# A change to a kernel

A Trainium2 kernel in raw Bass. Each change is traced through the code before it is run; then its result is given, and at the end why.

## The inputs

From the reference program:

~~~python
kernel_name = 'mk_perceiver_d1_seqx_r2_0fbcc1'
~~~

The reference program's inputs, by name, type and shape:

~~~text
x: float32 [1, 256, 512]
ctx_1024: float32 [1, 25088, 512]
L0_xattn_Wk: float32 [512, 512]
L0_xattn_Wv: float32 [512, 512]
L0_xattn_bv: float32 [512]
L0_xattn_Wq: float32 [512, 512]
L0_xattn_bq: float32 [512]
L0_xattn_Wo: float32 [512, 512]
L0_xattn_bo: float32 [512]
L0_attn_W1: float32 [512, 512]
L0_attn_W2: float32 [512, 512]
L0_attn_bias: float32 [512]
L0_attn_embeddings_table: float32 [21, 512]
L0_ffn_router_w: float32 [8, 512]
L0_ffn_expert_bias: float32 [8]
L0_ffn_w1: float32 [8, 1024, 512]
L0_ffn_w3: float32 [8, 1024, 512]
L0_ffn_w2: float32 [8, 512, 1024]
L0_ffn_sw1: float32 [2, 1024, 512]
L0_ffn_sw3: float32 [2, 1024, 512]
L0_ffn_sw2: float32 [2, 512, 1024]
~~~

## The kernel

This version passes the check below. Parts that the changes do not touch are left out, as marked.

~~~python
from contextlib import ExitStack
import math
import concourse.bass as bass
from concourse import mybir
P = 128
F32 = mybir.dt.float32
F16 = mybir.dt.float16
U32 = mybir.dt.uint32
ALU = mybir.AluOpType
ACT = mybir.ActivationFunctionType
AX = mybir.AxisListType
D = 512
DC = D // P
TOK = 256
TB = TOK // P
KEYS = 25088
KT = 7
GK = KT * P
NG = KEYS // GK
HALF = GK // 2
PAIRS = 4
TAPS = 21
SPLIT_TAP = 6
PE_TAPS = [(3, j) for j in range(1, TAPS)] + [(2, j) for j in range(SPLIT_TAP, TAPS)]
NE = 8
NS = 2
NX = NS + NE
ND = NS + 3
NC = NX - ND
HID = 1024
HB = HID // P
HH = HID // 2
PIECE = 2048
PIECES = 3 * 4096 // PIECE
SC = 1.0 / math.sqrt(D)
LN_P = 12 * math.log(2.0)
WSC = 64.0
EPS = 1e-5
def need(eng, sem, count):
    if not (isinstance(count, int) and count <= 0):
        eng.wait_ge(sem, count)
def perceiver_kernel(nc, x, ctx_nat, ctx_t, wmats, bq, bv, bo, bias, table, router, ebias, wexp, out):
    with ExitStack() as keep:
        def sb(name, shape, dt, stack=keep):
            return stack.enter_context(nc.sbuf_tensor(name, shape, dt))
        def sem(name):
            return keep.enter_context(nc.semaphore(name))
# ... lines 48 to 50 left out
        bo_b = sb("bo_b", [P, D], F32, mid_rows)
        bias_b = sb("bias_b", [P, D], F32, mid_rows)
        mid_rows.close()
        wraw5 = sb("wraw5", [P, PIECE], F32)
        acc = sb("acc", [P, TB, D], F32)
        ebias_b = sb("ebias_b", [P, NE], F32)
        bq_sb = sb("bq_sb", [P, DC], F32)
        bv_sb = sb("bv_sb", [P, DC], F32)
        table_sb = sb("table_sb", [P, DC, TAPS], F32)
        router_sb = sb("router_sb", [P, DC, NE], F32)
# ... lines 61 to 97 left out
        wts = sb("wts", [P, 4, DC, D], F32, old)
# ... lines 99 to 115 left out
        rawN = sb("rawN", [P, 2, KT, D], F32, att)
# ... lines 117 to 123 left out
        qTh = sb("qTh", [P, DC, TOK], F16, att)
        qTl = sb("qTl", [P, DC, TOK], F16, att)
# ... lines 126 to 148 left out
        sil = sb("sil", [P, 2, TOK], F32)
        hf = sb("hf", [P, 2, TOK], F32)
        hh = sb("hh", [P, 4, TOK], F16)
        hl = sb("hl", [P, 4, TOK], F16)
        mid_end = sb("mid_end", [P, 2 * (TAPS - 1) * DC // 2], F32)
        wl = sb("wl", [P, 2, PIECES, PIECE], F16)
        xn = prob[:, :, 0:D]
        x_sb = rawN[:, 1, 4:6, :]
        xnT = rawN[:, 1, 0:2, :].rearrange("p a (b t) -> p (a b) t", t=TOK)
        qpT = rawN[:, 1, 2:4, :].rearrange("p a (b t) -> p (a b) t", t=TOK)
        ps = keep.enter_context(nc.psum_tensor("ps", [P, 8, 512], F32))
        psS = ps[:, 0:4, :]
        psT = ps[:, 4:6, :]
        psO = ps[:, 6:8, :]
        def cols(bank):
            return ps[:, bank:bank + 2, :].rearrange("p a (b t) -> p (a b) t", t=TOK)
        def square(m):
            parts = wts[:, m].rearrange("p c n -> p (c n)").bitcast(F16).rearrange("p (s c n) -> p s c n", s=2, n=D)
            return parts[:, 0], parts[:, 1]
        landing = [wraw[:, k] for k in range(4)] + [wraw4[:], wraw5[:]]
        def w13(t, par, m):
            return t[:, par, 2 * m:2 * m + 2, :].rearrange("p a (c h) -> p (a c) h", h=HID)
        def w2(t, par):
            return t[:, par, 4:6, :].rearrange("p a (c n) -> p (a c) n", n=D)
        s_x = [sem(f"s_x{b}") for b in range(TB)]
        s_wq = sem("s_wq")
        s_wk = sem("s_wk")
        s_small = sem("s_small")
# ... lines 177 to 197 left out
        s_std = sem("s_std")
        s_norm = sem("s_norm")
        s_pe = sem("s_pe")
        s_ev = sem("s_ev")
        s_eva = sem("s_eva")
        s_res = sem("s_res")
        s_diag = sem("s_diag")
        s_xh = sem("s_xh")
        s_xl = sem("s_xl")
        s_qh = sem("s_qh")
        s_ql = sem("s_ql")
        s_hiT = sem("s_hiT")
        s_loT = sem("s_loT")
        s_hiN = sem("s_hiN")
        s_loN = sem("s_loN")
        s_S = sem("s_S")
        s_cm = sem("s_cm")
        s_mx = sem("s_mx")
        s_ref = sem("s_ref")
# ... lines 217 to 264 left out
        PAIR_TILES = [(0, 2), (2, 4), (4, 6), (6, 7)]
        tok_view = lambda a: a.rearrange("o (b p) d -> p (o b) d", p=P)
        H_DONE = 1 + 2 * (TAPS - 1) + SPLIT_TAP
        block = keep.enter_context(nc.Block())
        @block.sync
        def _(sp):
            for b in range(TB):
                sp.dma_start(x_sb[:, b], tok_view(x)[:, b]).then_inc(s_x[b], 16)
            sp.dma_start(wts[:, 0], wmats[0]).then_inc(s_wq, 16)
            sp.dma_start(wts[:, 1], wmats[1]).then_inc(s_wk, 16)
            small = [(bq_sb[:], bq), (bv_sb[:], bv), (table_sb[:], table), (router_sb[:], router),
                     (bo_b[:], bo.partition_broadcast(P)), (bias_b[:], bias.partition_broadcast(P)),
                     (ebias_b[:], ebias.partition_broadcast(P))]
            for dst, src in small:
                sp.dma_start(dst, src).then_inc(s_small, 16)
            def load_t(g, slot):
                sp.dma_start(rawT[:, slot], ctx_t[g]).then_inc(s_rawT[slot], 16)
            def load_n(g, slot):
                sp.dma_start(rawN[:, slot], ctx_nat[g]).then_inc(s_rawN[slot], 16)
            def split_t(count):
                sp.wait_ge(s_hiT, 4 * count)
                sp.wait_ge(s_loT, 4 * count)
            def split_n(count):
                sp.wait_ge(s_hiN, 4 * count)
                sp.wait_ge(s_loN, 4 * count)
            load_t(0, 0)
            load_t(1, 1)
            load_n(0, 0)
            split_t(1)
            load_t(2, 0)
            sp.wait_ge(s_qh, 2)
            sp.wait_ge(s_ql, 2)
            sp.wait_ge(s_res, TB)
            load_n(1, 1)
            split_t(2)
            load_t(3, 1)
            split_n(1)
            load_n(2, 0)
            def load_square(m):
                if m > 0:
                    sp.wait_ge(s_sql, m)
                sp.dma_start(land[:], wmats[2 + m]).then_inc(s_land, 16)
            load_square(0)
            def pair(i):
                split_t(2 * i - 1)
                load_t(2 * i, 0)
                split_n(2 * i - 2)
                load_n(2 * i - 1, 1)
                split_t(2 * i)
                load_t(2 * i + 1, 1)
                split_n(2 * i - 1)
                load_n(2 * i, 0)
# ... lines 317 to 323 left out
            def load_piece(expert, k):
                sp.dma_start(landing[k], wexp[expert, :, k * PIECE:(k + 1) * PIECE]).then_inc(s_wraw[k], 16)
# ... lines 326 to 398 left out
        def _(act):
            def root(m):
                act.wait_ge(s_var, m + 1)
                nc.scalar.activation(std[:, m % TB:m % TB + 1], var_e[:, m % TB:m % TB + 1], ACT.Sqrt)\
                    .then_inc(s_std, 1)
            def hi_t(g, par, c):
                nc.scalar.activation(cTh[:, par, c], rawT[:, par, c], ACT.Copy).then_inc(s_hiT, 1)
            def hi_n(par, j):
                a, b = PAIR_TILES[j]
                nc.scalar.activation(cNh[:, par, a:b], rawN[:, par, a:b], ACT.Copy).then_inc(s_hiN, 1)
            def landed(sems, g, par):
                act.wait_ge(sems[par], (g - par) * 8 + 16)
            def exponentials(par, b):
                nc.scalar.activation(prob[:, b].rearrange("p (h k) -> p h k", h=2), psS[:, 2 * b:2 * b + 2, 0:HALF],
                                     ACT.Exp, bias=nb[:, par, b:b + 1], scale=SC,
                                     accum_out=rs[:, par, b:b + 1]).then_inc(s_exp, 1)
            def softmax(n, par):
                act.wait_ge(s_ref, 2 * n + 2)
                need(act, s_acc, 2 * n - 2)
                nc.scalar.activation(alpha[:, par, :], dm[:, par, :], ACT.Exp, scale=SC).then_inc(s_alpha, 1)
                need(act, s_T, PAIRS * n)
                for b in range(TB):
                    exponentials(par, b)
            def prob_hi(g, j):
                a, b = PAIR_TILES[j]
                act.wait_ge(s_T, PAIRS * g + j + 1)
                nc.scalar.activation(pTh[:, a:b], psT[:, j % 2, 0:(b - a) * TOK].rearrange("p (a t) -> p a t", t=TOK),
                                     ACT.Copy).then_inc(s_pth, 1)
            root(0)
            root(1)
            act.wait_ge(s_pe, 2)
            nc.scalar.activation(xnT[:, 2:4], cols(4)[:, 2:4], ACT.Copy).then_inc(s_eva, 1)
            act.wait_ge(s_small, 16 * 7)
            act.wait_ge(s_pe, 4)
            for c in (2, 3):
                last = nc.scalar.activation(qpT[:, c], cols(6)[:, c], ACT.Identity, bias=bq_sb[:, c:c + 1])
            last.then_inc(s_eva, 1)
            landed(s_rawT, 0, 0)
            for c in range(DC):
                hi_t(0, 0, c)
            for h in range(2):
                act.wait_ge(s_pe, 5 + h)
                nc.scalar.activation(qTh[:, 2 * h:2 * h + 2], cols(4)[:, 2 * h:2 * h + 2], ACT.Copy).then_inc(s_qh, 1)
            landed(s_rawT, 1, 1)
            for c in range(DC):
                hi_t(1, 1, c)
            landed(s_rawN, 0, 0)
            for j in range(PAIRS):
                hi_n(0, j)
            for b in range(TB):
                act.wait_ge(s_ref0, b + 1)
                exponentials(0, b)
            act.wait_ge(s_ref, 2)
            nc.scalar.activation(alpha[:, 0, :], dm[:, 0, :], ACT.Exp, scale=SC).then_inc(s_alpha, 1)
            def square_hi(m):
                if m < 2:
                    act.wait_ge(s_pe, 6)
                act.wait_ge(s_land, 16 * m + 16)
                nc.scalar.activation(square(m)[0], land[:], ACT.Copy, scale=WSC).then_inc(s_sqh, 1)
            def step(g, par, more_t=True, more=True):
                need(act, s_PV, 2 * g)
                for j in (0, 1):
                    prob_hi(g, j)
                if more_t:
                    landed(s_rawT, g + 2, par)
                    act.wait_ge(s_S, 2 * g + 2)
                    for c in range(DC):
                        hi_t(g + 2, par, c)
                for j in (2, 3):
                    prob_hi(g, j)
                if more:
                    landed(s_rawN, g + 1, 1 - par)
                    for j in (0, 1):
                        hi_n(1 - par, j)
                    softmax(g + 1, 1 - par)
                    for j in (2, 3):
                        hi_n(1 - par, j)
# ... lines 476 to 487 left out
            def split_hi(e, par, k):
                act.wait_ge(s_wraw[k], 16 * e + 16)
                nc.scalar.activation(wh[:, par, k], landing[k], ACT.Copy, scale=WSC).then_inc(s_whi, 1)
            act.wait_ge(s_PV, 2 * NG)
            split_hi(0, 0, 0)
            for h in range(2):
                act.wait_ge(s_pe, 7 + h)
                nc.scalar.activation(t1h[:, 2 * h:2 * h + 2], cols(0)[:, 2 * h:2 * h + 2], ACT.Copy).then_inc(s_eva, 1)
            split_hi(0, 0, 1)
            split_hi(0, 0, 2)
            for c in range(DC):
                act.wait_ge(s_pe, 9 + c // 2)
                nc.scalar.activation(xph[:, c, TAPS - 1:], cols(2)[:, c], ACT.Identity, bias=bv_sb[:, c:c + 1],
                                     scale=1.0 / WSC).then_inc(s_zh, 1)
            split_hi(0, 0, 3)
            root(2)
            root(3)
            act.wait_ge(s_pe, 14)
            nc.scalar.activation(xph[:, 2:4, TAPS - 1:], cols(0)[:, 2:4], ACT.Copy).then_inc(s_xph, 1)
            nc.scalar.activation(xpad[:, 2:4, TAPS - 1:], cols(0)[:, 2:4], ACT.Copy).then_inc(s_x3, 1)
            act.wait_ge(s_ev, 7)
            nc.scalar.activation(xph[:, 0:2, TAPS - 1:], xpad[:, 0:2, TAPS - 1:], ACT.Copy).then_inc(s_xph, 1)
            for c in (0, 1):
                act.wait_ge(s_zero, 1 + 2 * (TAPS - 2) + c + 1)
                nc.scalar.activation(t1h[:, c], t1[:, c], ACT.Copy).then_inc(s_hth, 1)
            act.wait_ge(s_pe, 15)
            nc.scalar.activation(t1[:, 3], ps[:, 6, 0:TOK], ACT.Copy, scale=1.0 / WSC).then_inc(s_x3, 1)
            act.wait_ge(s_x3, 2)
            nc.scalar.activation(t1h[:, 3], t1[:, 3], ACT.Copy).then_inc(s_hth, 1)
            act.wait_ge(s_zero, H_DONE)
            nc.scalar.activation(t1h[:, 2], t1[:, 2], ACT.Copy).then_inc(s_hth, 1)
            root(4)
            root(5)
            for h in range(2):
                act.wait_ge(s_pe, 19 + h)
                nc.scalar.activation(xTh[:, 2 * h:2 * h + 2], cols(6)[:, 2 * h:2 * h + 2], ACT.Copy).then_inc(s_xh, 1)
            split_hi(0, 0, 4)
            split_hi(0, 0, 5)
            def silu(i, slot):
                act.wait_ge(s_H, i + 1)
                need(act, s_h, i - 1)
                nc.scalar.activation(sil[:, slot % 2], ps[:, slot, 0:TOK], ACT.Silu, scale=1.0 / WSC).then_inc(s_sil, 1)
            def hidden_hi(i, slot):
                act.wait_ge(s_h, i + 1)
                need(act, s_h2, i - 3)
                nc.scalar.activation(hh[:, slot], hf[:, slot % 2], ACT.Copy).then_inc(s_hh, 1)
            def gathered_rows(r, bank_h, bank_l):
                act.wait_ge(s_xg, r + 1)
                nc.scalar.activation(xgh[:], ps[:, bank_h, :].rearrange("p (c t) -> p c t", t=P), ACT.Copy)\
                    .then_inc(s_xgh, 1)
                nc.scalar.activation(xgl[:], ps[:, bank_l, :].rearrange("p (c t) -> p c t", t=P), ACT.Copy)\
                    .then_inc(s_xgl, 1)
# ... lines 540 to 561 left out
                def half(h):
                    act.wait_ge(s_c1, 2 * r + h + 1)
                    need(act, s_cp, 2 * (r - 1) + h + 1)
                    nc.scalar.activation(csil[:, h], ps[:, 2 * h, :], ACT.Silu, scale=1.0 / WSC).then_inc(s_csil, 1)
                def hidden(h):
                    act.wait_ge(s_cT, 2 * r + h + 1)
                    nc.scalar.activation(chh[:, 4 * h:4 * h + 4], ps[:, 4 + h, :].rearrange("p (c t) -> p c t", t=P),
                                         ACT.Copy).then_inc(s_chh, 1)
                def split(k):
                    if r < NC - 1:
                        split_hi(e + 1, 1 - par, k)
# ... lines 573 to 593 left out
        def _(dve):
            V = nc.vector
            steps = [0]
            def done(ins):
                steps[0] += 1
                ins.then_inc(s_dve, 1)
                dve.wait_ge(s_dve, steps[0])
            def norm(m, src, dst, make):
                made = [0] * TB
                for b in range(TB):
                    if m == 0:
                        make(b)
                    else:
                        make(b).then_inc(s_dve, 1)
                        steps[0] += 1
                        made[b] = steps[0]
                    if b == 0:
                        need(dve, s_dve, made[0])
                        V.bn_stats(stats[:, 0], src[:, 0]).then_inc(s_stats, 1)
                dve.wait_ge(s_stats, m + 1)
                V.bn_aggr(mv[:, 0], stats[:, 0]).then_inc(s_mean, 1)
                need(dve, s_dve, made[1])
                V.bn_stats(stats[:, 1], src[:, 1]).then_inc(s_stats, 1)
                dve.wait_ge(s_mean, m + 1)
                V.tensor_scalar(var_e[:, 0:1], mv[:, 0, 1:2], EPS, None, ALU.add).then_inc(s_var, 1)
                dve.wait_ge(s_stats, m + 2)
                V.bn_aggr(mv[:, 1], stats[:, 1]).then_inc(s_mean, 1)
                dve.wait_ge(s_mean, m + 2)
                V.tensor_scalar(var_e[:, 1:2], mv[:, 1, 1:2], EPS, None, ALU.add).then_inc(s_var, 1)
                for b in range(TB):
                    dve.wait_ge(s_std, m + b + 1)
                    done(V.reciprocal(rstd[:, b:b + 1], std[:, b:b + 1]))
                    V.tensor_scalar(dst[:, b], src[:, b], mv[:, b, 0:1], rstd[:, b:b + 1],
                                    ALU.subtract, ALU.mult).then_inc(s_norm, 1)
            def lo_t(g, par, c):
                dve.wait_ge(s_hiT, 4 * g + c + 1)
                V.tensor_tensor(cTl[:, par, c], rawT[:, par, c], cTh[:, par, c], ALU.subtract).then_inc(s_loT, 1)
            def lo_n(g, par, j):
                a, b = PAIR_TILES[j]
                dve.wait_ge(s_hiN, 4 * g + j + 1)
                V.tensor_tensor(cNl[:, par, a:b], rawN[:, par, a:b], cNh[:, par, a:b], ALU.subtract).then_inc(s_loN, 1)
            def reference_max(n, par):
                for b in range(TB):
                    dve.wait_ge(s_S, 2 * n + b + 1)
                    V.tensor_reduce(cm[:, b:b + 1], psS[:, 2 * b:2 * b + 2, 0:HALF], AX.XY, ALU.max).then_inc(s_cm, 1)
                dve.wait_ge(s_cm, 2 * n + 2)
                V.tensor_tensor(mx[:, par], mx[:, 1 - par], cm[:], ALU.max).then_inc(s_mx, 1)
                dve.wait_ge(s_mx, n)
                V.tensor_scalar(nb[:, par], mx[:, par], -SC, LN_P, ALU.mult, ALU.add).then_inc(s_ref, 1)
                V.tensor_tensor(dm[:, par], mx[:, 1 - par], mx[:, par], ALU.subtract).then_inc(s_ref, 1)
            def prob_lo(g, j):
                a, b = PAIR_TILES[j]
                dve.wait_ge(s_pth, PAIRS * g + j + 1)
                V.tensor_tensor(pTl[:, a:b], psT[:, j % 2, 0:(b - a) * TOK].rearrange("p (a t) -> p a t", t=TOK),
                                pTh[:, a:b], ALU.subtract).then_inc(s_ptl, 1)
            def accumulate(g, par, final=False):
                dve.wait_ge(s_exp, 2 * g + 2)
                dve.wait_ge(s_alpha, g + 1)
                need(dve, s_den, 2 * g)
                for b in range(TB):
                    V.scalar_tensor_tensor(den[:, b:b + 1], den[:, b:b + 1], alpha[:, par, b:b + 1],
                                           rs[:, par, b:b + 1], ALU.mult, ALU.add).then_inc(s_den, 1)
                if final:
                    dve.wait_ge(s_den, 2 * NG)
                    done(V.reciprocal(rden[:], den[:]))
                need(dve, s_acc, 2 * g)
                for b in range(TB):
                    dve.wait_ge(s_PV, 2 * g + b + 1)
                    V.scalar_tensor_tensor(acc[:, b], acc[:, b], alpha[:, par, b:b + 1], psO[:, b],
                                           ALU.mult, ALU.add).then_inc(s_acc, 1)
                    if final:
                        dve.wait_ge(s_acc, 2 * g + b + 1)
                        V.tensor_scalar(acc[:, b], acc[:, b], rden[:, b:b + 1], None, ALU.mult).then_inc(s_ev, 1)
            V.memset(mx[:], -1e30).then_inc(s_init, 1)
            V.memset(den[:], 0.0).then_inc(s_init, 1)
            V.memset(acc[:], 0.0).then_inc(s_init, 1)
            norm(0, x_sb, xn, lambda b: dve.wait_ge(s_x[b], 16))
            dve.wait_ge(s_pe, 1)
            V.tensor_copy(xnT[:, 0:2], cols(4)[:, 0:2]).then_inc(s_ev, 1)
            dve.wait_ge(s_small, 16 * 7)
            dve.wait_ge(s_pe, 3)
            for c in (0, 1):
                last = V.tensor_scalar(qpT[:, c], cols(6)[:, c], bq_sb[:, c:c + 1], None, ALU.add)
            last.then_inc(s_ev, 1)
            for c in range(DC):
                lo_t(0, 0, c)
            for h in range(2):
                dve.wait_ge(s_qh, h + 1)
                V.tensor_tensor(qTl[:, 2 * h:2 * h + 2], cols(4)[:, 2 * h:2 * h + 2], qTh[:, 2 * h:2 * h + 2],
                                ALU.subtract).then_inc(s_ql, 1)
            for c in range(DC):
                lo_t(1, 1, c)
            dve.wait_ge(s_init, 3)
            for b in range(TB):
                dve.wait_ge(s_S, b + 1)
                V.tensor_reduce(cm[:, b:b + 1], psS[:, 2 * b:2 * b + 2, 0:HALF], AX.XY, ALU.max).then_inc(s_cm, 1)
                dve.wait_ge(s_cm, b + 1)
                done(V.tensor_tensor(mx[:, 0, b:b + 1], mx[:, 1, b:b + 1], cm[:, b:b + 1], ALU.max))
                V.tensor_scalar(nb[:, 0, b:b + 1], mx[:, 0, b:b + 1], -SC, LN_P, ALU.mult, ALU.add).then_inc(s_ref0, 1)
            V.tensor_tensor(dm[:, 0], mx[:, 1], mx[:, 0], ALU.subtract).then_inc(s_ref, 2)
            for j in range(PAIRS):
                lo_n(0, 0, j)
            def step(g, par, more_t=True, more=True):
                for j in (0, 1):
                    prob_lo(g, j)
                if more_t:
                    for c in (0, 1, 2):
                        lo_t(g + 2, par, c)
                for j in (2, 3):
                    prob_lo(g, j)
                if more_t:
                    lo_t(g + 2, par, 3)
                if more:
                    reference_max(g + 1, 1 - par)
                    for j in range(PAIRS):
                        lo_n(g + 1, 1 - par, j)
                accumulate(g, par, final=not more)
            def square_lo(m):
                dve.wait_ge(s_sqh, m + 1)
                hi, lo = square(m)
                V.scalar_tensor_tensor(lo.rearrange("p c n -> p (c n)"), land[:].rearrange("p c n -> p (c n)"), WSC,
                                       hi.rearrange("p c n -> p (c n)"), ALU.mult, ALU.subtract).then_inc(s_sql, 1)
            step(0, 0)
            square_lo(0)
# ... lines 718 to 727 left out
            def split_lo(e, par, k, a=0, b=PIECE):
                n = PIECES * e + k
                dve.wait_ge(s_whi, n + 1)
                last = V.scalar_tensor_tensor(wl[:, par, k, a:b], landing[k][:, a:b], WSC, wh[:, par, k, a:b],
                                              ALU.mult, ALU.subtract)
                if b == PIECE:
                    last.then_inc(s_wlo, 1)
            dve.wait_ge(s_PV, 2 * NG)
            V.memset(xpad[:, :, 0:TAPS - 1], 0.0)
            V.memset(xph[:, :, 0:TAPS - 1], 0.0)
            V.memset(xpl[:, :, 0:TAPS - 1], 0.0).then_inc(s_zero, 1)
            for h in range(2):
                dve.wait_ge(s_eva, 3 + h)
                V.tensor_tensor(t1l[:, 2 * h:2 * h + 2], cols(0)[:, 2 * h:2 * h + 2], t1h[:, 2 * h:2 * h + 2],
                                ALU.subtract).then_inc(s_ev, 1)
            for k in range(2):
                split_lo(0, 0, k)
            for c in range(DC):
                dve.wait_ge(s_zh, 2 * (c // 2) + 2)
                V.tensor_scalar(t2[:, c], cols(2)[:, c], 1.0 / WSC, bv_sb[:, c:c + 1], ALU.mult, ALU.add)\
                    .then_inc(s_x3d, 1)
                if c % 2 == 1:
                    dve.wait_ge(s_x3d, c + 1)
                    V.tensor_tensor(xpl[:, c - 1:c + 1, TAPS - 1:], t2[:, c - 1:c + 1], xph[:, c - 1:c + 1, TAPS - 1:],
                                    ALU.subtract).then_inc(s_zl, 1)
            split_lo(0, 0, 2)
            dve.wait_ge(s_res, TB)
            def attended(b):
                dve.wait_ge(s_pe, 11 + b)
                return V.scalar_tensor_tensor(x1[:, b], ps[:, 4 + b, :], 1.0 / WSC, x1[:, b], ALU.mult, ALU.add)
            norm(TB, x1, acc, attended)
            dve.wait_ge(s_pe, 13)
            V.tensor_copy(xpad[:, 0:2, TAPS - 1:], cols(0)[:, 0:2]).then_inc(s_ev, 1)
            dve.wait_ge(s_ev, 7)
            dve.wait_ge(s_x3, 1)
            dve.wait_ge(s_zero, 1)
            order_dve = [(c, j) for j in range(1, TAPS) for c in (0, 1)]
            order_dve += [(2, j) for j in range(1, TAPS) if (2, j) not in PE_TAPS]
            step_of = {}
            for n, (c, j) in enumerate(order_dve):
                src = xpad[:, c, TAPS - 1 - j:TAPS - 1 - j + TOK]
                tap = table_sb[:, c, j:j + 1]
                if j == 1:
# ... lines 771 to 775 left out
                step_of[c] = n + 2
            dve.wait_ge(s_pe, 16)
            dve.wait_ge(s_zero, step_of[2])
            V.scalar_tensor_tensor(t1[:, 2], ps[:, 7, 0:TOK], 1.0 / WSC, t1[:, 2], ALU.mult, ALU.add)\
                .then_inc(s_zero, 1)
            dve.wait_ge(s_hth, 4)
            V.tensor_tensor(t1l[:, 2], t1[:, 2], t1h[:, 2], ALU.subtract).then_inc(s_ht2, 1)
            dve.wait_ge(s_res, 2 * TB)
            def mixed(b):
                dve.wait_ge(s_pe, 17 + b)
                return V.scalar_tensor_tensor(macc[:, b], ps[:, 2 + b, :], 1.0 / WSC, x1[:, b], ALU.mult, ALU.add)
            norm(2 * TB, macc, acc, mixed)
# ... lines 788 to 825 left out
            def route_order():
                dve.wait_ge(s_load, 1)
                done(V.tensor_copy(load[:], ps[:, 6, 0:NE]))
                done(V.max(load_top[:], load[:]))
                V.max_index(order[:], load_top[:], load[:]).then_inc(s_order, 1)
                dve.wait_ge(s_order, 1)
                done(V.tensor_copy(order_f[:], order[:]))
                for b in range(TB):
                    for r in range(NE):
                        last = V.scalar_tensor_tensor(picked[:, b, r], iota8[:], order_f[:, r:r + 1], cbase[:, b],
                                                      ALU.is_equal, ALU.mult, accum_out=comb[:, b, NS + r:NS + r + 1])
                done(last)
            def route_mine():
                V.tensor_scalar(mine16[:], comb[:, :, ND:NX], 0.0, None, ALU.is_gt).then_inc(s_mine, 1)
                V.tensor_scalar(mine[:], comb[:, :, ND:NX], 0.0, None, ALU.is_gt).then_inc(s_mine, 1)
                dve.wait_ge(s_mine, 2)
                done(V.tensor_scalar(comb[:, :, ND:NX], comb[:, :, ND:NX], WSC, None, ALU.mult))
            def route_places():
                dve.wait_ge(s_slot, 1)
                done(V.tensor_copy(slot[:], ps[:, 6, 0:TB * NC].rearrange("p (b r) -> p b r", r=NC)))
                dve.wait_ge(s_iota, 3)
                for r in range(NC):
                    for b in range(TB):
                        last = V.tensor_scalar(place[:, r, b], iota_s[:], slot[:, b, r:r + 1], mine[:, b, r:r + 1],
                                               ALU.is_equal, ALU.mult)
                last.then_inc(s_place, 1)
            def route_places_t():
                dve.wait_ge(s_placeT, 1)
                V.tensor_copy(placeT[:, 0:4], ps[:, 6, :].bitcast(F16).rearrange("p (r t) -> p r t", t=TOK))\
                    .then_inc(s_placed, 1)
                V.tensor_copy(placeT[:, 4], ps[:, 7, 0:TOK // 2].bitcast(F16)).then_inc(s_placed, 1)
            def rows_lo():
                dve.wait_ge(s_xnh, 1)
                V.tensor_tensor(xnl[:], acc[:], xnh[:], ALU.subtract).then_inc(s_xnl, 1)
            routing = {(0, 1): route_top, (0, 2): route_weights, (0, 3): rows_lo, (0, 6): route_order,
                       (0, 7): route_mine, (1, 4): route_places, (2, 4): route_places_t}
            def product(i, slot):
                dve.wait_ge(s_sil, i + 1)
                need(dve, s_hl, i - 1)
                V.tensor_tensor(hf[:, slot % 2], sil[:, slot % 2], ps[:, slot, TOK:2 * TOK], ALU.mult)\
                    .then_inc(s_h, 1)
            def hidden_lo(i, slot):
                dve.wait_ge(s_hh, i + 1)
                V.tensor_tensor(hl[:, slot], hf[:, slot % 2], hh[:, slot], ALU.subtract).then_inc(s_hl, 1)
# ... lines 870 to 898 left out
            def gathered(r):
                e, par = ND + r, (ND + r) % 2
                def half(h):
                    dve.wait_ge(s_csil, 2 * r + h + 1)
                    need(dve, s_cT, 2 * (r - 1) + h + 1)
                    V.tensor_tensor(ch[:, h], csil[:, h], ps[:, 2 * h + 1, :], ALU.mult).then_inc(s_cp, 1)
                def hidden(h):
                    dve.wait_ge(s_chh, 2 * r + h + 1)
                    V.tensor_tensor(chl[:, 4 * h:4 * h + 4], ps[:, 4 + h, :].rearrange("p (c t) -> p c t", t=P),
                                    chh[:, 4 * h:4 * h + 4], ALU.subtract).then_inc(s_chl, 1)
                def split(k, a=0, b=PIECE):
                    if r < NC - 1:
                        split_lo(e + 1, 1 - par, k, a, b)
# ... lines 912 to 926 left out
                dve.wait_ge(s_yh, r + 1)
                V.scalar_tensor_tensor(yl[:], ps[:, 6, :], 1.0 / WSC, yh[:], ALU.mult, ALU.subtract).then_inc(s_yl, 1)
            for r in range(NC):
                gathered(r)
            combine(NX - 1)
        @block.tensor
        def _(pe):
            mm = nc.tensor.matmul
            def transpose_rows(bank, src, sem, count):
                for b in range(TB):
                    pe.wait_ge(sem, count + b + 1)
                    for c in range(DC):
                        last = nc.tensor.transpose(cols(bank)[:, c, b * P:(b + 1) * P], src[:, b, c * P:(c + 1) * P],
                                                   ident[:])
                        if b == TB - 1 and c % 2 == 1:
                            last.then_inc(s_pe, 1)
            def project_t(bank, w, src):
                for o, cs in ((0, (0, 1)), (2, (0, 1)), (0, (2, 3)), (1, range(DC)), (2, (2, 3)), (3, range(DC))):
                    for c in cs:
                        if o == 0 and c % 2 == 0:
                            pe.wait_ge(s_ev if c == 0 else s_eva, w + 1)
                        last = mm(cols(bank)[:, o], wts[:, w, c, o * P:(o + 1) * P], src[:, c],
                                  start=(c == 0), stop=(c == DC - 1))
                    if o % 2 == 1:
                        last.then_inc(s_pe, 1)
            def scores(n, par, b, first=False):
                for q, k in ((qTh, cTh), (qTh, cTl), (qTl, cTh)):
                    for c in range(DC):
                        if first and k is cTh and c % 2 == 0:
                            pe.wait_ge(s_qh if q is qTh else s_ql, c // 2 + 1)
                        for h in range(2):
                            last = mm(psS[:, 2 * b + h, 0:HALF], q[:, c, b * P:(b + 1) * P],
                                      k[:, par, c, h * HALF:(h + 1) * HALF],
                                      start=(c == 0 and q is qTh and k is cTh), stop=(c == DC - 1 and q is qTl))
                last.then_inc(s_S, 1)
            def transposes(g, j):
                a, b = PAIR_TILES[j]
                for t in range(a, b):
                    for q in range(TB):
                        last = nc.tensor.transpose(psT[:, j % 2, (t - a) * TOK + q * P:(t - a) * TOK + (q + 1) * P],
                                                   prob[:, q, t * P:(t + 1) * P], ident[:])
                last.then_inc(s_T, 1)
            def keep_warm(count, bank):
                for _ in range(count):
                    mm(ps[:, bank, 0:P], ident[:], ident[:], start=True, stop=True)
            pe.wait_ge(s_ident, 2)
            keep_warm(11, 0)
            transpose_rows(4, xn, s_norm, 0)
            pe.wait_ge(s_wq, 16)
            project_t(6, 0, xnT)
            pe.wait_ge(s_wk, 16)
            project_t(4, 1, qpT)
            pe.wait_ge(s_hiT, 4)
            pe.wait_ge(s_loT, 4)
            for b in range(TB):
                scores(0, 0, b, first=(b == 0))
            keep_warm(8, 4)
            def step(g, par, more=True):
                pe.wait_ge(s_exp, 2 * g + 2)
                need(pe, s_ptl, PAIRS * g)
                for j in (0, 1):
                    transposes(g, j)
                if more:
                    pe.wait_ge(s_hiT, 4 * g + 8)
                    pe.wait_ge(s_loT, 4 * g + 8)
                    scores(g + 1, 1 - par, 0)
                for j in (2, 3):
                    pe.wait_ge(s_ptl, PAIRS * g + j - 1)
                    transposes(g, j)
                if more:
                    scores(g + 1, 1 - par, 1)
                pe.wait_ge(s_hiN, 4 * g + 4)
                pe.wait_ge(s_loN, 4 * g + 4)
                need(pe, s_acc, 2 * g)
                for b in range(TB):
                    for t in range(KT):
                        if b == 0 and t % 2 == 0:
                            pe.wait_ge(s_pth, PAIRS * g + t // 2 + 1)
                            pe.wait_ge(s_ptl, PAIRS * g + t // 2 + 1)
                        for p, k in ((pTh, cNh), (pTh, cNl), (pTl, cNh)):
                            last = mm(psO[:, b, :], p[:, t, b * P:(b + 1) * P], k[:, par, t],
                                      start=(t == 0 and p is pTh and k is cNh), stop=(t == KT - 1 and p is pTl))
                    last.then_inc(s_PV, 1)
            step(0, 0)
            with pe.Fori(0, (NG - 4) // 2) as i:
                step(2 * i + 1, 1)
                step(2 * i + 2, 0)
            step(NG - 3, 1)
            step(NG - 2, 0)
            step(NG - 1, 1, more=False)
            transpose_rows(0, acc, s_ev, 2)
            def parts(out, lhs, rhs, first, final):
                mm(out, lhs[0], rhs[0], start=first, stop=False)
                mm(out, lhs[0], rhs[1], start=False, stop=False)
                return mm(out, lhs[1], rhs[0], start=False, stop=final)
            pe.wait_ge(s_sql, 4)
            sq = [square(m) for m in range(4)]
            for o in range(DC):
                for w, x16 in ((0, t1h), (1, t1h), (0, t1l)):
                    for c in range(DC):
                        if o == 0 and w == 0 and c % 2 == 0:
                            if x16 is t1h:
                                pe.wait_ge(s_eva, 3 + c // 2)
                            else:
                                pe.wait_ge(s_ev, 5 + c // 2)
                        last = mm(cols(2)[:, o], sq[0][w][:, c, o * P:(o + 1) * P], x16[:, c],
                                  start=(c == 0 and w == 0 and x16 is t1h), stop=(c == DC - 1 and x16 is t1l))
                if o % 2 == 1:
                    last.then_inc(s_pe, 1)
            def rows(pair, c, b, pad=0):
                return [t[:, c, pad + b * P:pad + (b + 1) * P] for t in pair]
            def of(m, c):
                return [w[:, c] for w in sq[m]]
            def hi_rows(bank, b, pair, m, c, pad, first):
                for p in range(2):
                    mm(ps[:, bank, :], rows(pair, c, b, pad)[0], of(m, c)[p], start=(first and p == 0), stop=False)
            def lo_rows(bank, b, pair, m, c, pad, final):
                return mm(ps[:, bank, :], rows(pair, c, b, pad)[1], of(m, c)[0], start=False, stop=final)
            for c in range(DC):
# ... lines 1046 to 1049 left out
            for c in range(DC):
                pe.wait_ge(s_zl, c // 2 + 1)
                last = lo_rows(4, 0, (xph, xpl), 1, c, TAPS - 1, c == DC - 1)
            last.then_inc(s_pe, 1)
            for c in range(2, DC):
                hi_rows(5, 1, (xph, xpl), 1, c, TAPS - 1, False)
# ... lines 1056 to 1073 left out
            for n, (c, j) in enumerate(PE_TAPS):
# ... lines 1075 to 1078 left out
                if final:
                    last.then_inc(s_pe, 1)
            def chunk(b, c):
                if c < 2:
                    pe.wait_ge(s_hth, c + 1)
                    pe.wait_ge(s_htl, c + 1)
                elif c == 3:
                    pe.wait_ge(s_hth, 3)
                    pe.wait_ge(s_htl, 3)
                else:
                    pe.wait_ge(s_hth, 4)
                    pe.wait_ge(s_ht2, 1)
                return parts(ps[:, 2 + b, :], rows((t1h, t1l), c, b), of(3, c), False, c == 2)
            for b, c in ((0, 0), (0, 1), (0, 3), (1, 0), (1, 1)):
                chunk(b, c)
            chunk(0, 2).then_inc(s_pe, 1)
            chunk(1, 3)
            chunk(1, 2).then_inc(s_pe, 1)
            keep_warm(6, 5)
            transpose_rows(6, acc, s_norm, 2 * TB)
            def router_logits():
                pe.wait_ge(s_ev, 8)
                for b in range(TB):
                    for c in range(DC):
                        last = mm(ps[:, 6, NE * b:NE * b + NE], t2[:, c, b * P:(b + 1) * P], router_sb[:, c],
                                  start=(c == 0), stop=(c == DC - 1))
                last.then_inc(s_pe, 1)
            def first(e, par, b):
                i = HB * e + b
                if b == 0:
                    pe.wait_ge(s_whi, PIECES * e + 4)
                    pe.wait_ge(s_wlo, PIECES * e + 4)
                need(pe, s_h, i - 3)
                for m in range(2):
                    for w, xt in ((wh, xTh), (wl, xTh), (wh, xTl)):
                        for c in range(DC):
                            if i == 0 and m == 0 and w is wh and c % 2 == 0:
                                pe.wait_ge(s_xh if xt is xTh else s_xl, c // 2 + 1)
                            last = mm(ps[:, b % 4, m * TOK:(m + 1) * TOK], w13(w, par, m)[:, c, b * P:(b + 1) * P],
                                      xt[:, c], start=(c == 0 and w is wh and xt is xTh),
# ... lines 1119 to 1135 left out
            def count_rows():
                pe.wait_ge(s_chosen, 1)
                pe.wait_ge(s_iota, 6)
                for b in range(TB):
                    last = mm(ps[:, 6, 0:NE], ones16[:], chosen16[:, b], start=(b == 0), stop=(b == TB - 1))
                last.then_inc(s_load, 1)
            def number_rows():
                pe.wait_ge(s_mine, 1)
                mm(ps[:, 6, 0:NC], before16[:], mine16[:, 0], start=True, stop=True)
                mm(ps[:, 6, NC:2 * NC], ones16[:], mine16[:, 0], start=True, stop=False)
                mm(ps[:, 6, NC:2 * NC], before16[:], mine16[:, 1], start=False, stop=True).then_inc(s_slot, 1)
            def turn_places():
                pe.wait_ge(s_place, 1)
                for r in range(NC):
                    for b in range(TB):
                        o = ((r % 4) * TB + b) * P
                        last = nc.tensor.transpose(ps[:, 6 + r // 4, :].bitcast(F16)[:, o:o + P], place[:, r, b],
                                                   ident16[:])
                last.then_inc(s_placeT, 1)
            def gather(r, bank_h, bank_l):
                for bank, rows in ((bank_h, xnh), (bank_l, xnl)):
                    for c in range(DC):
                        for b in range(TB):
                            last = mm(ps[:, bank, c * P:(c + 1) * P], rows[:, b, c * P:(c + 1) * P], place[:, r, b],
                                      start=(b == 0), stop=(b == TB - 1))
                last.then_inc(s_xg, 1)
            def first_gather():
                pe.wait_ge(s_xnl, 1)
                pe.wait_ge(s_placed, 2)
                gather(0, 6, 7)
            routing = {(0, 4): count_rows, (1, 2): number_rows, (2, 2): turn_places, (ND - 1, 5): first_gather}
            def expert(e, par):
                for b in range(2, HB + 2):
                    if b < HB:
                        first(e, par, b)
                    elif e < ND - 1:
                        first(e + 1, 1 - par, b - HB)
                    if (e, b) in routing:
                        routing[e, b]()
                    second(e, par, b - 2)
            def scatter(r):
                pe.wait_ge(s_yh, r + 1)
                for b in range(TB):
                    mm(ps[:, 7 - b, :], placeT[:, r, b * P:(b + 1) * P], yh[:], start=True, stop=False)
                    if b == 0:
                        pe.wait_ge(s_yl, r + 1)
                    mm(ps[:, 7 - b, :], placeT[:, r, b * P:(b + 1) * P], yl[:], start=False, stop=True)\
                        .then_inc(s_cs, 1)
            def gathered(r):
                e, par = ND + r, (ND + r) % 2
                def matrix(m, h):
                    for w, xt in ((wh, xgh), (wl, xgh), (wh, xgl)):
                        if xt is xgl:
                            pe.wait_ge(s_xgl, r + 1)
                        for c in range(DC):
                            last = mm(ps[:, 2 * h + m, :], xt[:, c], w13(w, par, m)[:, c, h * HH:(h + 1) * HH],
                                      start=(c == 0 and w is wh and xt is xgh), stop=(c == DC - 1 and xt is xgl))
                    return last
                def turn(h):
                    pe.wait_ge(s_cp, 2 * r + h + 1)
                    for c in range(4):
                        last = nc.tensor.transpose(ps[:, 4 + h, c * P:(c + 1) * P], ch[:, h, c * P:(c + 1) * P],
                                                   ident[:])
                    last.then_inc(s_cT, 1)
                def output(h):
                    pe.wait_ge(s_chh, 2 * r + h + 1)
                    for hd, w in ((chh, wh), (chh, wl), (chl, wh)):
                        if hd is chl:
                            pe.wait_ge(s_chl, 2 * r + h + 1)
                        for b in range(4 * h, 4 * h + 4):
                            last = mm(ps[:, 6, :], hd[:, b], w2(w, par)[:, b],
                                      start=(b == 0 and hd is chh and w is wh), stop=(b == HB - 1 and hd is chl))
                    return last
# ... lines 1209 to 1240 left out
def kernel(**inputs):
# ... lines 1242 to 1245 left out
    def chunks(w):
        return w.reshape(DC, P, -1).transpose(1, 0, 2)
    def piece(w):
        return w.reshape(-1, P, w.shape[1]).transpose(1, 0, 2).reshape(P, -1)
# ... lines 1250 to 1270 left out
    for name, v in arrays.items():
        ins[f"{name}_dram"] = np.ascontiguousarray(v)
        args.append(nc.dram_tensor(f"{name}_dram", v.shape, mybir.dt.from_np(v.dtype), kind="ExternalInput").ap())
    args.append(nc.dram_tensor("out_dram", a["x"].shape, F32, kind="ExternalOutput").ap())
# ... lines 1275 to 1278 left out
~~~

## The check

Each version is built for the chip and then run in the instruction-level simulator with its race detector on. The run must end, and the outputs must be finite and agree with the reference within bounds. A version can fail by a data race, a semaphore race, a deadlock, NaN or inf, wrong values, a read of memory that it has not written, or a refusal by the build. The simulator fills memory that was never written with NaN and refuses most reads of bytes that still belong to an earlier tile. The race detector takes semaphore waits and drains, with what follows from them, as order. Queue order serves between TensorE's matmuls and transposes, except in the row-tile case below; on another engine it does not order a compute instruction's write after an earlier compute instruction's read, whatever the distance. It also counts as data races, when nothing orders them, two engines on one PSUM bank and 32-partition quadrant, reads included; two matmuls from different row tiles of one tiling mode into one bank and quadrant; and two Pool instructions in which different Q7 cores both read or both write the same 16 partitions, the cores being counted from each operand's start partition. A wait on an engine's compute instruction covers its earlier compute instructions. Most reads of SBUF or PSUM bytes last written under another tensor's name are refused, padding included.

## Change 1, to the kernel above

~~~diff
--- before.py
+++ after.py
@@ -155,7 +155,8 @@
         xn = prob[:, :, 0:D]
         x_sb = rawN[:, 1, 4:6, :]
         xnT = rawN[:, 1, 0:2, :].rearrange("p a (b t) -> p (a b) t", t=TOK)
-        qpT = rawN[:, 1, 2:4, :].rearrange("p a (b t) -> p (a b) t", t=TOK)
+        qp16 = rawN[:, 1, 2:4, :].rearrange("p a n -> p (a n)").bitcast(F16).rearrange("p (s c t) -> p s c t", s=2, t=TOK)
+        qph, qpl = qp16[:, 0], qp16[:, 1]
         ps = keep.enter_context(nc.psum_tensor("ps", [P, 8, 512], F32))
         psS = ps[:, 0:4, :]
         psT = ps[:, 4:6, :]
@@ -204,6 +205,10 @@
         s_diag = sem("s_diag")
         s_xh = sem("s_xh")
         s_xl = sem("s_xl")
+        s_wkh = sem("s_wkh")
+        s_wkl = sem("s_wkl")
+        s_qph = sem("s_qph")
+        s_qpl = sem("s_qpl")
         s_qh = sem("s_qh")
         s_ql = sem("s_ql")
         s_hiT = sem("s_hiT")
@@ -272,11 +277,6 @@
                 sp.dma_start(x_sb[:, b], tok_view(x)[:, b]).then_inc(s_x[b], 16)
             sp.dma_start(wts[:, 0], wmats[0]).then_inc(s_wq, 16)
             sp.dma_start(wts[:, 1], wmats[1]).then_inc(s_wk, 16)
-            small = [(bq_sb[:], bq), (bv_sb[:], bv), (table_sb[:], table), (router_sb[:], router),
-                     (bo_b[:], bo.partition_broadcast(P)), (bias_b[:], bias.partition_broadcast(P)),
-                     (ebias_b[:], ebias.partition_broadcast(P))]
-            for dst, src in small:
-                sp.dma_start(dst, src).then_inc(s_small, 16)
             def load_t(g, slot):
                 sp.dma_start(rawT[:, slot], ctx_t[g]).then_inc(s_rawT[slot], 16)
             def load_n(g, slot):
@@ -288,6 +288,11 @@
                 sp.wait_ge(s_hiN, 4 * count)
                 sp.wait_ge(s_loN, 4 * count)
             load_t(0, 0)
+            small = [(bq_sb[:], bq), (bv_sb[:], bv), (table_sb[:], table), (router_sb[:], router),
+                     (bo_b[:], bo.partition_broadcast(P)), (bias_b[:], bias.partition_broadcast(P)),
+                     (ebias_b[:], ebias.partition_broadcast(P))]
+            for dst, src in small:
+                sp.dma_start(dst, src).then_inc(s_small, 16)
             load_t(1, 1)
             load_n(0, 0)
             split_t(1)
@@ -428,17 +433,23 @@
             root(1)
             act.wait_ge(s_pe, 2)
             nc.scalar.activation(xnT[:, 2:4], cols(4)[:, 2:4], ACT.Copy).then_inc(s_eva, 1)
+            act.wait_ge(s_wk, 16)
+            for h in range(2):
+                nc.scalar.activation(square(2)[0][:, 2 * h:2 * h + 2], wts[:, 1, 2 * h:2 * h + 2], ACT.Copy, scale=WSC)\
+                    .then_inc(s_wkh, 1)
             act.wait_ge(s_small, 16 * 7)
-            act.wait_ge(s_pe, 4)
-            for c in (2, 3):
-                last = nc.scalar.activation(qpT[:, c], cols(6)[:, c], ACT.Identity, bias=bq_sb[:, c:c + 1])
-            last.then_inc(s_eva, 1)
             landed(s_rawT, 0, 0)
-            for c in range(DC):
-                hi_t(0, 0, c)
+            for h in range(2):
+                act.wait_ge(s_pe, 3 + h)
+                for c in (2 * h, 2 * h + 1):
+                    nc.scalar.activation(qph[:, c], cols(6)[:, c], ACT.Identity, bias=bq_sb[:, c:c + 1])\
+                        .then_inc(s_qph, 1)
+                for c in (2 * h, 2 * h + 1):
+                    hi_t(0, 0, c)
             for h in range(2):
                 act.wait_ge(s_pe, 5 + h)
-                nc.scalar.activation(qTh[:, 2 * h:2 * h + 2], cols(4)[:, 2 * h:2 * h + 2], ACT.Copy).then_inc(s_qh, 1)
+                nc.scalar.activation(qTh[:, 2 * h:2 * h + 2], cols(4)[:, 2 * h:2 * h + 2], ACT.Copy, scale=1.0 / WSC)\
+                    .then_inc(s_qh, 1)
             landed(s_rawT, 1, 1)
             for c in range(DC):
                 hi_t(1, 1, c)
@@ -505,7 +516,7 @@
             act.wait_ge(s_pe, 14)
             nc.scalar.activation(xph[:, 2:4, TAPS - 1:], cols(0)[:, 2:4], ACT.Copy).then_inc(s_xph, 1)
             nc.scalar.activation(xpad[:, 2:4, TAPS - 1:], cols(0)[:, 2:4], ACT.Copy).then_inc(s_x3, 1)
-            act.wait_ge(s_ev, 7)
+            act.wait_ge(s_ev, 6)
             nc.scalar.activation(xph[:, 0:2, TAPS - 1:], xpad[:, 0:2, TAPS - 1:], ACT.Copy).then_inc(s_xph, 1)
             for c in (0, 1):
                 act.wait_ge(s_zero, 1 + 2 * (TAPS - 2) + c + 1)
@@ -670,17 +681,22 @@
             norm(0, x_sb, xn, lambda b: dve.wait_ge(s_x[b], 16))
             dve.wait_ge(s_pe, 1)
             V.tensor_copy(xnT[:, 0:2], cols(4)[:, 0:2]).then_inc(s_ev, 1)
+            for h in range(2):
+                dve.wait_ge(s_wkh, h + 1)
+                V.scalar_tensor_tensor(square(2)[1][:, 2 * h:2 * h + 2], wts[:, 1, 2 * h:2 * h + 2], WSC,
+                                       square(2)[0][:, 2 * h:2 * h + 2], ALU.mult, ALU.subtract).then_inc(s_wkl, 1)
             dve.wait_ge(s_small, 16 * 7)
-            dve.wait_ge(s_pe, 3)
-            for c in (0, 1):
-                last = V.tensor_scalar(qpT[:, c], cols(6)[:, c], bq_sb[:, c:c + 1], None, ALU.add)
-            last.then_inc(s_ev, 1)
-            for c in range(DC):
-                lo_t(0, 0, c)
+            for h in range(2):
+                for c in (2 * h, 2 * h + 1):
+                    dve.wait_ge(s_qph, 2 * h + 2)
+                    V.scalar_tensor_tensor(qpl[:, c], cols(6)[:, c], bq_sb[:, c:c + 1], qph[:, c], ALU.add, ALU.subtract)\
+                        .then_inc(s_qpl, 1)
+                for c in (2 * h, 2 * h + 1):
+                    lo_t(0, 0, c)
             for h in range(2):
                 dve.wait_ge(s_qh, h + 1)
-                V.tensor_tensor(qTl[:, 2 * h:2 * h + 2], cols(4)[:, 2 * h:2 * h + 2], qTh[:, 2 * h:2 * h + 2],
-                                ALU.subtract).then_inc(s_ql, 1)
+                V.scalar_tensor_tensor(qTl[:, 2 * h:2 * h + 2], cols(4)[:, 2 * h:2 * h + 2], 1.0 / WSC,
+                                       qTh[:, 2 * h:2 * h + 2], ALU.mult, ALU.subtract).then_inc(s_ql, 1)
             for c in range(DC):
                 lo_t(1, 1, c)
             dve.wait_ge(s_init, 3)
@@ -737,7 +753,7 @@
             V.memset(xph[:, :, 0:TAPS - 1], 0.0)
             V.memset(xpl[:, :, 0:TAPS - 1], 0.0).then_inc(s_zero, 1)
             for h in range(2):
-                dve.wait_ge(s_eva, 3 + h)
+                dve.wait_ge(s_eva, 2 + h)
                 V.tensor_tensor(t1l[:, 2 * h:2 * h + 2], cols(0)[:, 2 * h:2 * h + 2], t1h[:, 2 * h:2 * h + 2],
                                 ALU.subtract).then_inc(s_ev, 1)
             for k in range(2):
@@ -758,7 +774,7 @@
             norm(TB, x1, acc, attended)
             dve.wait_ge(s_pe, 13)
             V.tensor_copy(xpad[:, 0:2, TAPS - 1:], cols(0)[:, 0:2]).then_inc(s_ev, 1)
-            dve.wait_ge(s_ev, 7)
+            dve.wait_ge(s_ev, 6)
             dve.wait_ge(s_x3, 1)
             dve.wait_ge(s_zero, 1)
             order_dve = [(c, j) for j in range(1, TAPS) for c in (0, 1)]
@@ -940,15 +956,41 @@
                                                    ident[:])
                         if b == TB - 1 and c % 2 == 1:
                             last.then_inc(s_pe, 1)
-            def project_t(bank, w, src):
+            def project_q():
                 for o, cs in ((0, (0, 1)), (2, (0, 1)), (0, (2, 3)), (1, range(DC)), (2, (2, 3)), (3, range(DC))):
                     for c in cs:
                         if o == 0 and c % 2 == 0:
-                            pe.wait_ge(s_ev if c == 0 else s_eva, w + 1)
-                        last = mm(cols(bank)[:, o], wts[:, w, c, o * P:(o + 1) * P], src[:, c],
+                            pe.wait_ge(s_ev if c == 0 else s_eva, 1)
+                        last = mm(cols(6)[:, o], wts[:, 0, c, o * P:(o + 1) * P], xnT[:, c],
                                   start=(c == 0), stop=(c == DC - 1))
                     if o % 2 == 1:
                         last.then_inc(s_pe, 1)
+            def project_k():
+                hi, lo = square(2)
+                def hi_part(o, cs):
+                    for c in cs:
+                        for w in (hi, lo):
+                            mm(cols(4)[:, o], w[:, c, o * P:(o + 1) * P], qph[:, c], start=(c == 0 and w is hi), stop=False)
+                def lo_part(o):
+                    for c in range(DC):
+                        if o == 0:
+                            pe.wait_ge(s_qpl, c + 1)
+                        last = mm(cols(4)[:, o], hi[:, c, o * P:(o + 1) * P], qpl[:, c], start=False, stop=(c == DC - 1))
+                    return last
+                pe.wait_ge(s_wkl, 1)
+                pe.wait_ge(s_qph, 2)
+                hi_part(0, (0, 1))
+                hi_part(2, (0, 1))
+                pe.wait_ge(s_wkl, 2)
+                pe.wait_ge(s_qph, 4)
+                hi_part(0, (2, 3))
+                hi_part(2, (2, 3))
+                lo_part(0)
+                hi_part(1, range(DC))
+                lo_part(1).then_inc(s_pe, 1)
+                lo_part(2)
+                hi_part(3, range(DC))
+                lo_part(3).then_inc(s_pe, 1)
             def scores(n, par, b, first=False):
                 for q, k in ((qTh, cTh), (qTh, cTl), (qTl, cTh)):
                     for c in range(DC):
@@ -973,9 +1015,8 @@
             keep_warm(11, 0)
             transpose_rows(4, xn, s_norm, 0)
             pe.wait_ge(s_wq, 16)
-            project_t(6, 0, xnT)
-            pe.wait_ge(s_wk, 16)
-            project_t(4, 1, qpT)
+            project_q()
+            project_k()
             pe.wait_ge(s_hiT, 4)
             pe.wait_ge(s_loT, 4)
             for b in range(TB):
@@ -1014,7 +1055,7 @@
             step(NG - 3, 1)
             step(NG - 2, 0)
             step(NG - 1, 1, more=False)
-            transpose_rows(0, acc, s_ev, 2)
+            transpose_rows(0, acc, s_ev, 1)
             def parts(out, lhs, rhs, first, final):
                 mm(out, lhs[0], rhs[0], start=first, stop=False)
                 mm(out, lhs[0], rhs[1], start=False, stop=False)
@@ -1026,9 +1067,9 @@
                     for c in range(DC):
                         if o == 0 and w == 0 and c % 2 == 0:
                             if x16 is t1h:
-                                pe.wait_ge(s_eva, 3 + c // 2)
+                                pe.wait_ge(s_eva, 2 + c // 2)
                             else:
-                                pe.wait_ge(s_ev, 5 + c // 2)
+                                pe.wait_ge(s_ev, 4 + c // 2)
                         last = mm(cols(2)[:, o], sq[0][w][:, c, o * P:(o + 1) * P], x16[:, c],
                                   start=(c == 0 and w == 0 and x16 is t1h), stop=(c == DC - 1 and x16 is t1l))
                 if o % 2 == 1:
@@ -1097,7 +1138,7 @@
             keep_warm(6, 5)
             transpose_rows(6, acc, s_norm, 2 * TB)
             def router_logits():
-                pe.wait_ge(s_ev, 8)
+                pe.wait_ge(s_ev, 7)
                 for b in range(TB):
                     for c in range(DC):
                         last = mm(ps[:, 6, NE * b:NE * b + NE], t2[:, c, b * P:(b + 1) * P], router_sb[:, c],
~~~

### Trace

1. Diff, hunk by hunk.
- `qpT` (fp32, `rawN[:, 1, 2:4]`) becomes `qp16`, an F16 view split into `qph`, `qpl`.
- New semaphores `s_wkh`, `s_wkl`, `s_qph`, `s_qpl`.
- SP: the seven `small` loads move after `load_t(0, 0)`.
- ACT: splits `wts[:, 1]` into `square(2)[0]`, writes `qph`, scales `qTh` by 1/WSC; one `s_eva` increment goes; `s_ev` wait 7→6.
- DVE: writes `square(2)[1]`, `qpl`, scaled `qTl`; one `s_ev` increment goes; `s_eva` 3+h→2+h; `s_ev` 7→6.
- PE: `project_t` becomes `project_q` (banks 6, 7) and `project_k` (banks 4, 5); waits on `s_ev`/`s_eva` drop by one; `router_logits` 8→7.

2. Shapes. `rawN[:, 1, 2:4, :]` holds 2·512 fp32 = 1024 words, so 2048 F16 = 2·4·256, which fits `(s c t)`. `x_sb` sits at 4:6 and `xnT` at 0:2, so no bytes overlap. `square(2)` lies in `wts[:, 2]`, 4·512 words = 2·4·512 F16. Both views keep their tensor's name, so nothing is read under another name.

3. `s_ev` count. DVE now gives 1 (`xnT`), 2 and 3 (final `accumulate`), 4 and 5 (`t1l`), 6 (`xpad`); the increment that `router_logits` awaits is among lines left out, formerly number 8 and now 7. Waits: `project_q` 1, `transpose_rows(0, acc, s_ev, 1)` 2 and 3, `t1l` 4 and 5, xpad 6. These agree. `s_eva`: 1 (`xnT`), 2 and 3 (`t1h`); waits 1, 2+h, 2+c//2. Any wait on these two in left-out lines cannot be checked.

4. `s_pe` count. `transpose_rows(4, ...)` gives 1, 2; `project_q` gives 3 after o=1 and 4 after o=3; `project_k` gives 5 after `lo_part(1)` and 6 after `lo_part(3)`. ACT waits 3+h for `qph` and 5+h for `qTh`. Later numbers keep their places.

5. Can the waits form a cycle? ACT: `s_pe` 2, `s_wk`, two `s_wkh`, `s_small`, rawT, `s_pe` 3, `qph` 0 and 1, `hi_t` 0 and 1, `s_pe` 4, `qph` 2 and 3, `hi_t` 2 and 3, `s_pe` 5. DVE: `xnT`, `s_wkh` 1 and 2, `s_small`, `s_qph` 2, `qpl` 0 and 1, `lo_t` 0 and 1 (`s_hiT` 1, 2), `s_qph` 4, `qpl` 2 and 3. PE needs `s_wkl` 1, `s_qph` 2, `s_wkl` 2, `s_qph` 4, then `s_qpl` 1 to 4. `project_q` needs only the `xnT` increments, so `s_pe` 3 and 4 come first. SP reaches all small loads before `split_t(1)`. No cycle.

6. Does a `start` wipe an open group? The Trainium skill's PSUM page says `first_mm` clears the bits of the whole 2 KiB bank in the written quadrants. In bank 4, o=0 starts at `hi_part(0, (0, 1))`, continues with (2, 3), and ends at `lo_part(0)`; only then does `hi_part(1, range(DC))` start. In bank 5, o=2 ends at `lo_part(2)` before `hi_part(3)`. `start=(c == 0 and w is hi)` is true once per column block. In `project_q`, o=0 ends before o=1 starts, and o=2 before o=3. Sound.

7. PSUM bank conflicts. ACT reads bank 6 after `s_pe` 3, while PE goes on only in bank 7. DVE reads bank 6 for both columns after `s_qph` ≥ 2, thus after both ACT reads; ACT is then in bank 7. For h=1 the wait is 4. `project_k` writes banks 4 and 5, whose `xnT` readers were awaited through `s_ev` 1 and `s_eva` 1. ACT's `qTh` reads bank 4 after `s_pe` 5 as PE writes bank 5; DVE's `qTl` follows `s_qh` h+1. DVE has lost its direct `s_pe` 3 wait, but `s_qph` comes from ACT instructions behind `act.wait_ge(s_pe, 3 + h)`, which orders PE's writes first.

8. Do the later squares overwrite live bytes? `square_hi(2)` does not wait on `s_pe` itself (`if m < 2`), yet it now rewrites `wts[:, 2]`, read by PE up to `lo_part(3)`. ACT has already passed `act.wait_ge(s_pe, 5 + h)` with h=1, so 6 is met beforehand. DVE's read of `square(2)[0]` precedes `s_wkl`, which PE awaited before `s_pe` 6. `square_lo(2)` follows `s_sqh`. For `wts[:, 1]`, ACT's own early read precedes `s_wkh`, hence `s_wkl`, hence `s_pe` 6, so its later write there is ordered by more than queue order.

9. `load_n(1, 1)` lands on `qph`/`qpl`. SP waits `s_qh` 2, `s_ql` 2, `s_res` TB; `s_qh` 2 follows `s_pe` 6, after every PE read, and `s_qpl` 4 was awaited before that, which covers DVE's reads of `qph`. Closed.

10. Small loads. ACT and DVE keep `s_small, 16 * 7` before touching `bq_sb`; all seven increments are needed for 112, so a shared semaphore is safe. `router_sb` is read by PE behind a DVE increment later than that wait. Pool's waits are left out and unaltered by the diff.

11. Operand legality. `qpl` has one PSUM input (`cols(6)`), one SBUF input and a [P, 1] fp32 scalar; `qTl` has one PSUM input. Outputs are F16 in SBUF. The `wkl` inputs both start at partition 0. PE gets F16 pairs with 256 output columns.

12. Values. `hi + lo` represents 64·wk, and `qph + qpl` represents q plus bias; hi·qph, lo·qph and hi·qpl are summed, and only lo·qpl is dropped, a relative size near 2^-22. `cols(4)` is 64 times the old result; `scale=1.0 / WSC` in `qTh` and the multiply in `qTl` undo it. Nothing is scaled twice.

13. Forecast. Each printed count and bank order closes. The riskiest new access is `wts[:, 2]` used early and then rewritten by `square_hi(2)`; ACT's wait for `s_pe` 6 before `qTh` closes it. What remains is an unprinted use of `s_ev` or `s_eva`. A pass is expected.

Verdict before the run: it passes the check (chance of passing: 89 in 100).

### Result

The version passed the check. It also gave the right result on a Trainium2 chip.

## Why change 1 passed

A near version failed with a data race:

~~~text
PsumBankConflict: PSUM bank conflict (core 0): DVE READ(ps) and the earlier Activation READ(ps) both use PSUM bank 6, partitions 0-31, and nothing orders them: the earlier instruction is Activation instruction #7 and engine DVE is only synchronized with Activation instructions through #6.
Prior Instruction I-608 : ACT Activation out=[dt.float16@rawN_set+9472:[[14336, 128], [1, 256]]] in=[dt.float32@ps_set+3328:[[4096, 128], [1, 256]], dt.float32@bq_sb_set+1:[[4, 128], [1, 1]], 1, 0] func=ActivationFunctionType.Identity  update:S[s_qph]++1
[cut]
~~~

From that version to this one:

~~~diff
--- before.py
+++ after.py
@@ -689,5 +689,5 @@
             for h in range(2):
                 for c in (2 * h, 2 * h + 1):
-                    dve.wait_ge(s_qph, c + 1)
+                    dve.wait_ge(s_qph, 2 * h + 2)
                     V.scalar_tensor_tensor(qpl[:, c], cols(6)[:, c], bq_sb[:, c:c + 1], qph[:, c], ALU.add, ALU.subtract)\
                         .then_inc(s_qpl, 1)
~~~

The tightest place is PSUM bank 6 during the query split. `cols(6)` puts columns 0 and 1 in bank 6 and columns 2 and 3 in bank 7. ACT reads each column to write `qph[:, c]`, and DVE reads the same column for `qpl[:, c]`.

`dve.wait_ge(s_qph, 2 * h + 2)` keeps the two engines apart: DVE starts on bank 6 at `s_qph` 2, after both ACT reads, and on bank 7 at 4.

The near version waited for `c + 1`, so 1 before column 0. That covers the data for column 0, but ACT may still be reading column 1. The message shows exactly this. Its ACT instruction #7 reads `ps` at element 3328, which is 6·512 + 256, column 1 of bank 6. It writes `rawN` at F16 element 9472, `qph` column 1, and DVE was synchronized only through #6.

The rule comes from the check and the PSUM page: two engines may not touch one bank and quadrant unordered, reads against reads included. The page measured ScalarE-read with VectorE-read raising the collision error, with disjoint columns too. So the near version could raise that error on a chip if the two reads overlap in time (not run); the passing version gave the right result on one.

The trace in hindsight. Step 7 decided it: it names "after both ACT reads; ACT is then in bank 7", the condition the near version broke. Recounted: `s_pe` 3 and 4 from `project_q`, 5 and 6 from `project_k`; `s_ev` 1, 2–3, 4–5, 6; small loads 7·16 = 112. Step 13 put the greatest risk on `wts[:, 2]`, while the near version failed at step 7's place. Steps 3, 10 and 13 rested partly on left-out lines, the seventh `s_ev` increment among them. The pass settles the doubt about unprinted uses of `s_ev` and `s_eva` for the simulator, and the right output on the chip agrees.

To carry over. When a second engine is made to read PSUM columns that another engine reads one by one, check that its wait covers the other's last access to the whole bank and quadrant, not only the column it needs.
